# A change to a kernel

A Trainium2 kernel in raw Bass. Each change is traced through the code before it is run; then its result is given, and at the end why.

## The inputs

From the reference program:

~~~python
kernel_name = 'mk_seq_postln_d1_jaxref_r8_9aef4d'
~~~

The reference program's inputs, by name, type and shape:

~~~text
L0_attn_x: float32 [2, 2048, 128]
L0_attn_Wq: float32 [128, 512]
L0_attn_Wk: float32 [128, 512]
L0_attn_Wv: float32 [128, 128]
L0_attn_Wb: float32 [128, 4]
L0_attn_Wg: float32 [128, 128]
L0_attn_Wo: float32 [128, 128]
L0_attn_norm_w: float32 [32]
L0_ffn_gate_w: float32 [8, 128]
L0_ffn_w1: float32 [8, 128, 448]
L0_ffn_w2: float32 [8, 448, 128]
L0_ffn_w3: float32 [8, 128, 448]
~~~

## The kernel

This version passes the check below. Parts that the changes do not touch are left out, as marked.

~~~python
from contextlib import ExitStack
import numpy as np
import concourse.bass as bass
from concourse import mybir
F32 = mybir.dt.float32
F32R = mybir.dt.float32r
BF16 = mybir.dt.bfloat16
I32 = mybir.dt.int32
U32 = mybir.dt.uint32
ALU = mybir.AluOpType
ACT = mybir.ActivationFunctionType
AX = mybir.AxisListType
P = 128
B, S, D = 2, 2048, 128
H, DK, DV = 4, 128, 32
E, F, TOPK = 8, 448, 2
CAP = int(S * TOPK / E * 1.25)
FC, FT = F // P, F % P
HID = 2 * FC + 1
NT = B * S // P
NP = NT // B
U = B * H
ROWS = B * E * CAP
SPARE = 4 * P
CT = CAP // P
HALF = CAP // 2
W = D + 2
EPS = 1e-5
LG = 4
XF, XR = 5, 5
SCALE = DK ** -0.5
BLK = 16 * 32 + 16
VW = H * DV + H
XW = D + E
# ... lines 35 to 41 stand in the diff
YR, AR, VR = 4, 4, 4
def order_of_fills():
    return [(kind, p - back, part) for p in range(NP + LAST) for kind, back, part in STEP_FILLS if 0 <= p - back < NP]
FILLS = order_of_fills()
PLACE = {f: i for i, f in enumerate(FILLS)}
def bank(kind, n, part=0):
    return PLACE[kind, n, part] % 3
def group_of(n):
    return n if n < 2 else n // 2 + 1
def chunks_in(q):
    return (q,) if q < 2 else (2 * q - 2, 2 * q - 1)
def rows_in(q):
    return slice(64 * q, 64 * q + 64) if q < 2 else slice(0, P)
def at_group(what, n):
    if 0 <= n < NP and n == chunks_in(group_of(n))[-1]:
        what(group_of(n))
def at(what, n, *rest):
    if 0 <= n < NP:
        what(n, *rest)
def wait(eng, sem, value):
    if isinstance(value, int) and value <= 0:
        return
    eng.wait_ge(sem, value)
def apart(eng):
    eng.nop(nofuse=True)
class Link:
    def __init__(self, eng, sem):
        self.eng, self.sem, self.n, self.off = eng, sem, 0, 0
    def mark(self, ins):
        ins.then_inc(self.sem, 1)
        self.n += 1
        return self.n + self.off
    def until(self, value):
        self.eng.wait_ge(self.sem, value)
    def __call__(self, ins):
        self.until(self.mark(ins))
# ... lines 78 to 98 left out
def flipped(k):
    return (XB, slice(0, YT * P), slice(0, YT * P)) if k == 0 else (REST, slice(256, 512), slice(YT * P, CAP))
def build(nc, x, xT, WkT, WqT, Wvb, Wg, Wo, norm_w, gateT, w13_in, w2, out):
    xs_d = nc.dram_tensor("slots_in", (ROWS + SPARE, W), F32, kind="Internal").ap()
    x1_d = nc.dram_tensor("x1_store", (NT * P + 2 * CAP, D), F32, kind="Internal").ap()
    ad_d = nc.dram_tensor("a_diag", (U * 4, 2 * BLK), F32, kind="Internal").ap()
    xi_d = nc.dram_tensor("inv16", (2, 2, U * P, 16), F32, kind="Internal").ap()
    bd_d = nc.dram_tensor("den_store", (2, P, U), F32, kind="Internal").ap()
# ... lines 107 to 109 left out
    with ctx:
        def sb(name, shape, dt=F32):
            return ctx.enter_context(nc.sbuf_tensor(name, shape, dt))
        def sem(name):
            return ctx.enter_context(nc.semaphore(name))
        ps = ctx.enter_context(nc.psum_tensor("ps", [P, 8, 512], F32))
# ... lines 116 to 139 left out
        Nq = sb("Nq", [P, H, D])
        wvb = sb("wvb", [P, VW])
        wg = sb("wg", [P, H * DV])
        wo0 = sb("wo0", [P, D])
        wox = sb("wox", [P, XW])
        woT = sb("woT", [P, P])
        rx = sb("rx", [P, XW])
        nw = sb("nw", [P, 1])
        gt = sb("gt", [P, E])
        xTs = sb("xTs", [P, B, S])
        xk = sb("xk", [P, B, NP, D])
        y = sb("y", [P, YR, B, H, P])
        gq = sb("gq", [P, 2, B, H, P])
        PT = sb("PT", [P, 2, U, P])
        V = sb("V", [P, VR, B, H * DV])
        G = sb("G", [P, 2 * P])
        Vk = sb("Vk", [P, 2, U, DV])
        silu = sb("silu", [P, 2, 2 * P])
        ssd = sb("ssd", [P, 3, U])
        lns = sb("lns", [P, U])
        sq = sb("sq", [P, 2, U])
        eb = sb("eb", [P, 2, B, H])
        eg = sb("eg", [P, 2 * P])
        lsg = sb("lsg", [P, 2 * P])
        sg = sb("sg", [P, 2 * P])
        ab = sb("ab", [P, 256])
        denb = sb("denb", [P, 16])
        denp = sb("denp", [P, 16])
        cden = sb("cden", [P, 16])
        c2b = sb("c2b", [P, 16])
        a16 = sb("a16", [P, 16, 16])
        xs = sb("xs", [P, 2, 16, 16])
        prod = sb("prod", [P, 240])
        xi = sb("xi", [P, 2, 2 * U, 32])
        xh = sb("xh", [P, 2, U, 16])
# ... lines 175 to 181 stand in the diff
        Zs = sb("Zs", [P, B, H * DV])
        KSt = sb("KSt", [P, B, P])
        R = sb("R", [P, U, DV])
        dT = sb("dT", [P, B, P])
        dl = sb("dl", [P, U, DV])
        o = sb("o", [P, 2 * P])
        osq = sb("osq", [P, 2 * P])
        osl = sb("osl", [P, 2 * P])
        oln = sb("oln", [P, 2 * P])
        orms = sb("orms", [P, 2 * P])
        og = sb("og", [P, 2 * P])
        bst = sb("bst", [P, 2, 6])
        mv = sb("mv", [P, 2, 2])
        ve = sb("ve", [P, 2])
        vl = sb("vl", [P, 2])
        rstd = sb("rstd", [P, 2])
        x1 = sb("x1", [P, 2, B, TOPK, W])
        lg = sb("lg", [P, 2, E])
        v8 = sb("v8", [P, 2, 8])
        i8 = sb("i8", [P, 2, 8], U32)
        nm = sb("nm", [P, 2])
        e8 = sb("e8", [P, 2, 8])
        es = sb("es", [P, 2])
        idxf = sb("idxf", [P, 2, TOPK])
        oh = sb("oh", [P, 2, TOPK, E])
        M = sb("M", [P, 2, B, E], BF16)
        pr = sb("pr", [P, 2, TOPK, E])
        cnt = sb("cnt", [P, 4])
        sc = sb("sc", [P, 4])
        sl = sb("sl", [P, 4])
        sv = sb("sv", [P, 4])
        rs = sb("rs", [P, 2])
        wv = sb("wv", [P, 2, TOPK])
        slot = sb("slot", [P, 2, 4], U32)
        w13 = sb("w13", [P, 2, 2, F])
# ... lines 217 to 230 left out
        A = hb[:].rearrange("p a c t -> p (a c t)")[:, 0:AR * U * P].rearrange("p (r u t) -> p r u t", r=AR, u=U)
# ... lines 232 to 255 left out
        setup_dve = sem("setup_dve")
# ... lines 257 to 291 left out
        z64_out = sem("z64_out")
        w64_mm = sem("w64_mm")
        t64_out = sem("t64_out")
# ... lines 295 to 297 left out
        z128_out = sem("z128_out")
# ... lines 299 to 311 left out
        o_out = sem("o_out")
        sum_mm = sem("sum_mm")
        orms_out = sem("orms_out")
# ... lines 315 to 358 left out
        def tiles_of(g):
            return slice(LG * g, LG * g + LG)
# ... lines 361 to 369 left out
        def cols(n):
            return slice(n * P, n * P + P)
        @block.sync
        def _(sp):
# ... lines 374 to 386 left out
            def load_xk(k):
                some = slice(k * NP // XK_CHUNKS, (k + 1) * NP // XK_CHUNKS)
# ... lines 389 to 391 left out
            diagonal = ad_d.rearrange("b (r x) -> (b r) x", x=33)[:, 0:1].rearrange("(u p) o -> p u o", u=U)
# ... lines 393 to 408 left out
            def send_blocks(n):
# ... lines 410 to 415 left out
                for k in range(4):
                    sp.dma_start(ad_d[k::4, 0:1024].rearrange("u (r c) -> r u c", c=32),
                                 A[32 * k:32 * k + 32, n % AR, :, 32 * k:32 * k + 32]).then_inc(a_st, 16)
            def load_blocks(n):
                half = slice(64 * (n % 2), 64 * (n % 2) + 64)
# ... lines 421 to 467 left out
            for n in range(4):
# ... lines 469 to 472 left out
                else:
                    for k, tiles in enumerate((slice(0, YT), slice(YT, CT))):
# ... lines 475 to 505 left out
        def _(pe):
            mm = nc.tensor.matmul
# ... lines 508 to 516 left out
            def setup_keys():
                pe.wait_ge(wk_ld, 16)
                for h in range(H):
                    last = mm(ps[:, LV, D * h:D * h + D], wkT[:, h, :], wkT[:, h, :], start=True, stop=True)
                last.then_inc(setup_mm, 1)
            def setup_rest():
                pe.wait_ge(w_ld, 16 * (4 + H))
                for h in range(H):
                    last = mm(ps[:, ZA, D * h:D * h + D], wqT[:, h, :], wkT[:, h, :], start=True, stop=True)
                last.then_inc(setup_mm, 1)
                pe.wait_ge(consts_dve, 1)
                mm(ps[:, MB, 0:E], avg[:], gt[:], start=True, stop=True).then_inc(setup_mm, 1)
                pe.wait_ge(setup_dve, 1)
                pe.wait_ge(consts_pool, 2)
                nc.tensor.transpose(ps[:, OB, 0:P], wox[:, 0:D], ident[:]).then_inc(setup_mm, 1)
                pe.wait_ge(setup_dve, 3)
                mm(ps[:, OB, 256:256 + E], woT[:], rx[:, D:XW], start=True, stop=True).then_inc(setup_mm, 1)
            def products(to, whole, parts, n):
                if n < XF:
                    return mm(to, whole, xTs[:, :, cols(n)], start=True, stop=True)
                hi, lo = parts
                r = n % XR
                mm(to, hi, xhs[:, r], start=True, stop=False)
                mm(to, hi, xls[:, r], start=False, stop=False)
                return mm(to, lo, xhs[:, r], start=False, stop=True)
# ... lines 542 to 551 left out
            def values(n):
                to = free_bank("v", n)
                for b in range(B):
                    last = mm(ps[:, to, VW * b:VW * b + VW], xTs[:, b, cols(n)], wvb[:], start=True, stop=True)
                last.then_inc(fill_mm, 1)
            def key_key(n, b):
                pe.wait_ge(y_free, 2 * n + 2)
                to = free_bank("kk", n, b)
                mm(ps[:, to, :], xTs[:, b, cols(n)], y[:, n % YR, b].rearrange("p h t -> p (h t)"),
                   start=True, stop=True).then_inc(fill_mm, 1)
            def queries(n, g):
                if n == 0:
                    pe.wait_ge(setup_act, 2)
                to = free_bank("gq", n, g)
                for k in range(2):
                    last = products(ps[:, to, 256 * k:256 * k + 256].rearrange("p (b t) -> p b t", b=B),
                                    Nq[:, 2 * g + k, :], [w_[:, 2 * g + k, :] for w_ in Nqs], n)
                last.then_inc(fill_mm, 1)
            def key_query(n, b):
                pe.wait_ge(gq_out, 2 * n + 2)
                to = free_bank("kq", n, b)
                mm(ps[:, to, :], xTs[:, b, cols(n)], gq[:, n % 2, b].rearrange("p h t -> p (h t)"),
                   start=True, stop=True).then_inc(fill_mm, 1)
            def gate_in(n):
                to = free_bank("g", n)
                products(ps[:, to, 0:2 * P].rearrange("p (b t) -> p b t", b=B), wg[:], wgs, n).then_inc(fill_mm, 1)
            def z_32(n):
                pe.wait_ge(xh_out, n + 1)
                wait(pe, t128_out, n)
                apart(pe)
                for u in range(U):
                    for k in range(4):
                        s = slice(32 * k, 32 * k + 32)
                        last = mm(ps[s, LV, 16 * u:16 * u + 16], A[s, n % AR, u, s], xh[s, n % 2, u, :],
                                  start=True, stop=True)
                last.then_inc(z32_mm, 1)
            def w_32(n):
                pe.wait_ge(z32_out, n + 1)
                apart(pe)
                for u in range(U):
                    for k in range(4):
                        s = slice(32 * k, 32 * k + 32)
                        last = mm(ps[s, LV, 256 + 16 * u:256 + 16 * u + 16], xi[s, n % 2, u, :], z32[s, u, :],
                                  start=True, stop=True)
                last.then_inc(w32_mm, 1)
# ... lines 597 to 615 stand in the diff
                pe.wait_ge(tdiag_out, n + 1)
                pe.wait_ge(t64_out, n + 1)
                apart(pe)
# ... lines 619 to 625 stand in the diff
                pe.wait_ge(z128_out, n + 1)
                pe.wait_ge(x64_act, n + 1)
                pe.wait_ge(x64_dve, n + 1)
                apart(pe)
# ... lines 630 to 636 stand in the diff
                if p:
                    pe.wait_ge(zs_out, p)
                    pe.wait_ge(d_out, p)
                else:
                    pe.wait_ge(consts_dve, 1)
                apart(pe)
                for b in range(B):
                    for h in range(H):
                        last = mm(ps[DV * h:DV * h + DV, CB, P * b:P * b + P], Zs[:, b, DV * h:DV * h + DV],
                                  y[:, p % YR, b, h, :], start=True, stop=True)
                last.then_inc(ks_mm, 1)
            def turn_keys(p):
                pe.wait_ge(ks_out, p + 1)
                for b in range(B):
                    last = nc.tensor.transpose(ps[:, CB, 256 + P * b:256 + P * b + P], KSt[:, b, :], ident[:])
                last.then_inc(tr1_mm, 1)
            def deltas(p):
                pe.wait_ge(r_out, p + 1)
                pe.wait_ge(t128_out, p + 1)
                apart(pe)
                for u in range(U):
                    b, h = u // H, u % H
                    last = mm(ps[DV * h:DV * h + DV, CB, P * b:P * b + P], R[:, u, :], TT[:, u, :],
                              start=True, stop=True)
                last.then_inc(dT_mm, 1)
            def turn_deltas(p):
                pe.wait_ge(dT_out, p + 1)
                for b in range(B):
                    last = nc.tensor.transpose(ps[:, CB, 256 + P * b:256 + P * b + P], dT[:, b, :], ident[:])
                last.then_inc(tr2_mm, 1)
            def state_queries(p):
                wait(pe, orms_out, p)
                apart(pe)
                for b in range(B):
                    for h in range(H):
                        mm(ps[DV * h:DV * h + DV, OB, P * b:P * b + P], Zs[:, b, DV * h:DV * h + DV],
                           gq[:, p % 2, b, h, :], start=(b == 0), stop=False, skip_group_check=True)
            def new_state(p):
# ... lines 675 to 680 left out
                for b in range(B):
                    last = mm(ps[:, ZA, P * b:P * b + P], xk[:, b, p, :],
# ... lines 683 to 685 left out
            def outputs(p):
# ... lines 687 to 689 left out
                for u in range(U):
                    b, h = u // H, u % H
                    last = mm(ps[DV * h:DV * h + DV, OB, P * b:P * b + P], dl[:, u, :], PT[:, p % 2, u, :],
                              start=False, stop=True, skip_group_check=True)
                last.then_inc(o_mm, 1)
            def head_sums(p):
                pe.wait_ge(o_out, p + 1)
                mm(ps[:, OB, 256:512], heads[:], osq[:], start=True, stop=True).then_inc(sum_mm, 1)
            def project_x(p):
                if p:
                    pe.wait_ge(x1_ready, p)
                else:
                    pe.wait_ge(setup_dve, 4)
                for b in range(B):
                    mm(ps[:, MB, XW * b:XW * b + XW], xTs[:, b, cols(p)], rx[:], start=(b == 0), stop=False,
                       skip_group_check=True)
            def project(p):
                pe.wait_ge(og_out, p + 1)
                for b in range(B):
                    last = mm(ps[:, MB, XW * b:XW * b + XW], og[:, P * b:P * b + P], wox[:], start=False, stop=True,
                              skip_group_check=True)
                last.then_inc(proj_mm, 1)
            def count(p):
                if p:
                    mm(ps[:, ZA, 256:256 + B * E], rest[:], M[:, 1 - p % 2].rearrange("p b e -> p (b e)"),
# ... lines 715 to 717 left out
                mm(ps[:, ZA, 256:256 + B * E], tri[:], M[:, p % 2].rearrange("p b e -> p (b e)"),
                   start=False, stop=True, skip_group_check=True).then_inc(cum_mm, 1)
            def keep_on(n):
                for _ in range(n):
                    mm(ps[:, CB, 0:P], ident[:], ident[:], start=True, stop=True)
            setup_keys()
            pe.wait_ge(wv_ld, 16)
            pe.wait_ge(setup_act, 1)
            for p in range(NP + LAST):
                at(values, p - 1)
                at(turn_keys, p - 5)
                at(key_key, p - 1, 0)
                at(z_128, p - 5)
                at(project, p - 6)
                if p == NP + 5:
                    keep_on(9)
                at(key_query, p - 5, 1)
                at(w_128, p - 5)
                at(gate_in, p - 4)
                at(queries, p - 4, 0)
                at(deltas, p - 5)
                at(state_queries, p - 5)
                at(queries, p - 4, 1)
                at(turn_deltas, p - 5)
                at(key_key, p - 1, 1)
                if p == 1:
                    setup_rest()
                at(count, p - 6)
                if p == NP + 5:
                    keep_on(36)
                if p == 4:
                    keep_on(22)
                at(z_32, p - 4)
                at(outputs, p - 5)
                at(project_x, p - 5)
                at(keys, p, 0)
                at(w_32, p - 4)
                at(new_state, p - 5)
                at(key_query, p - 4, 0)
                at(z_64, p - 4)
                at(state_keys, p - 4)
                at(head_sums, p - 5)
                at(keys, p, 1)
                at(w_64, p - 4)
            def turn_tile(par, i):
                at, cols, _ = flipped(i // YT)
                to = cols.start + P * (i % YT)
                return nc.tensor.transpose(ps[:, at, to:to + P], xe[:, par, i, 0:D], ident[:])
            def flip_first():
                for k, tiles in enumerate((range(YT), range(YT, CT))):
                    pe.wait_ge(xe_first[k], 16)
                    for i in tiles:
                        last = turn_tile(0, i)
                    last.then_inc(xeT_mm if k else xeT_first, 1)
            def flip(n, par):
                pe.wait_ge(xe_ld[par], 8 * n + 8 * par)
                pe.wait_ge(xl_ready, 2 * n)
                wait(pe, ye_ready, CT * (n - 1))
                for i in range(CT):
                    last = turn_tile(par, i)
                last.then_inc(xeT_mm, 1)
            def hidden(n, e, we, par, first=False):
                pe.wait_ge(wl_ready, 2 * e + 2)
                if not first:
                    pe.wait_ge(xl_ready, 2 * n + 2)
                wh = w13h[:, we].rearrange("p k f -> p (k f)")
                wl = w13l[:, we].rearrange("p k f -> p (k f)")
                for s in range(8):
                    c1, c3, g = chunks_of(s)
                    cols = slice(HALF * g, HALF * g + HALF)
                    if first and s % 4 == 0:
                        pe.wait_ge(xl_ready, 1 + g)
                    for k, c in enumerate((c1, c3)):
                        if c is None:
                            continue
                        fill = fill_of(s) + k
                        old, m = (fill - 5, n) if fill >= 5 else (10 + fill if fill < 4 else 9, n - 1)
                        group, first = filled_by(old)
                        if first:
                            wait(pe, hs_ready, 8 * m + group + 1)
                        else:
                            wait(pe, h_ready, 8 * m + group + 1)
                        for t, (w_, x_) in enumerate(((wh, xeTh), (wh, xeTl), (wl, xeTh))):
                            last = mm(ps[:, HB[fill % 5], 0:HALF], w_[:, P * c:P * c + P], x_[:, par, cols],
                                      start=(t == 0), stop=(t == 2))
                    last.then_inc(h_mm, 1)
            def down(n, e, we, par, ahead=True):
# ... lines 805 to 807 left out
                def result(i, chunks, first, stop):
                    for c in chunks:
                        last = mm(result_at(i), hb[:, par, c, P * i:P * i + P], w2s[:, we, c, :],
# ... lines 811 to 819 left out
                for i in range(HALF // P):
                    for j in (i, YT + i):
                        rows_ = slice(0, FT) if j < YT else slice(FT, P)
                        last = mm(result_at(j), hb[rows_, par, FC, P * j:P * j + P], w2s[rows_, we, FC, :],
# ... lines 824 to 847 left out
        def _(act):
            link = Link(act, link_act)
            af = nc.scalar.activation
# ... lines 851 to 854 left out
            def keys_out(n, g):
                src = filled("y", n, g)
                wait(act, ks_mm, n - YR + 1)
                af(y[:, n % YR, :, 2 * g:2 * g + 2, :].rearrange("p b h t -> p h b t"),
                   ps[:, src, :].rearrange("p (h b t) -> p h b t", h=2, b=B), ACT.Copy).then_inc(y_free, 1)
            def values_out(n):
# ... lines 861 to 863 left out
                af(eb[:, n % 2], both[:, :, H * DV:VW], ACT.Exp, scale=-1.0).then_inc(den_out, 1)
                wait(act, vk_out, n - VR + 1)
                af(V[:, n % VR], both[:, :, 0:H * DV], ACT.Copy).then_inc(v_out, 1)
            def key_key_out(n, b):
                src = filled("kk", n, b)
                wait(act, z128_mm, n - AR + 1)
                af(A[:, n % AR, H * b:H * b + H, :], ps[:, src, :].rearrange("p (h t) -> p h t", h=H),
                   ACT.Copy).then_inc(a_out, 1)
            def queries_out(n, g):
                src = filled("gq", n, g)
                wait(act, o_mm, n - 1)
                af(gq[:, n % 2, :, 2 * g:2 * g + 2, :].rearrange("p b h t -> p h b t"),
                   ps[:, src, :].rearrange("p (h b t) -> p h b t", h=2, b=B), ACT.Copy).then_inc(gq_out, 1)
            def gate_out(n):
                src = filled("g", n)
                wait(act, silu_out, n)
                af(G[:], ps[:, src, 0:2 * P], ACT.Copy)
                af(eg[:], ps[:, src, 0:2 * P], ACT.Exp, scale=-1.0).then_inc(g_out, 1)
            def gate_sigmoid(n):
                act.wait_ge(g_out, n + 1)
                link(af(lsg[:], eg[:], ACT.Ln, bias=one[:]))
                af(sg[:], lsg[:], ACT.Exp, scale=-1.0).then_inc(sg_out, 1)
            def key_norms(n):
                act.wait_ge(ss_ld, 16 * n + 16)
                wait(act, vk_out, n - 1)
                link(af(lns[:], ssd[:, n % 3], ACT.Ln, bias=tiny[:]))
                af(sq[:, n % 2], lns[:], ACT.Exp, scale=0.5).then_inc(sq_out, 1)
            def deltas_out(p):
                act.wait_ge(dT_mm, p + 1)
                af(dT[:], ps[:, CB, 0:256].rearrange("p (b t) -> p b t", b=B), ACT.Copy).then_inc(dT_out, 1)
            def deltas_turned(p):
                act.wait_ge(tr2_mm, p + 1)
                wait(act, o_mm, p)
                af(dl[:].rearrange("p u d -> p (u d)"), ps[:, CB, 256:512], ACT.Copy).then_inc(d_out, 1)
            def t_diag(n):
                act.wait_ge(x32_out, n + 1)
                wait(act, dT_mm, n)
                for k in range(4):
                    s = slice(32 * k, 32 * k + 32)
                    last = af(TT[s, :, 32 * k:32 * k + 32], x32T[s, n % 2], ACT.Copy)
                last.then_inc(tdiag_out, 1)
            def x64_diag(n):
                wait(act, w128_mm, n)
                for b in range(B):
                    for k in range(2):
                        s = slice(32 * k, 32 * k + 32)
                        last = af(x64[64 * b + 32 * k:64 * b + 32 * k + 32, :, 32 * k:32 * k + 32],
                                  x32[s, H * b:H * b + H, :], ACT.Copy)
                last.then_inc(x64_act, 1)
# ... lines 913 to 924 stand in the diff
                act.wait_ge(o_mm, p + 1)
                wait(act, og_out, p)
                af(osq[:], ps[:, OB, 0:2 * P], ACT.Square)
                af(o[:], ps[:, OB, 0:2 * P], ACT.Copy).then_inc(o_out, 1)
            def head_norms(p):
                act.wait_ge(sum_mm, p + 1)
                link(af(oln[:], ps[:, OB, 256:512], ACT.Ln, scale=1.0 / DV, bias=eps[:]))
                af(orms[:], oln[:], ACT.Exp, scale=-0.5).then_inc(orms_out, 1)
            def x1_rstd(p):
                act.wait_ge(ve_out, p + 1)
                link(af(vl[:], ve[:], ACT.Ln))
                af(rstd[:], vl[:], ACT.Exp, scale=-0.5).then_inc(rstd_out, 1)
            def softmax(p):
                act.wait_ge(nm_out, p + 1)
                for j in range(2):
                    last = af(e8[:, j, :], v8[:, j, :], ACT.Exp, scale=rstd[:, j:j + 1], bias=nm[:, j:j + 1],
                              accum_out=es[:, j:j + 1])
                last.then_inc(e8_out, 1)
            def w_high(e, we, k):
                act.wait_ge(ew_ld[we], 8 * e + 16 - 8 * we)
                wait(act, h_mm, 16 * (e - 1))
                af(w13h[:, we, k, :], w13[:, we, k, :], ACT.Copy).then_inc(wh_ready, 1)
            def clear(p, i):
                k = 6 * (p - 6) + i - 2
                if 0 <= k < XS_ZEROS:
                    act.dma_start(xs_d[k * 8 * P:(k + 1) * 8 * P, :].rearrange("(p r) d -> p (r d)", p=P),
                                  zeros[:]).then_inc(xs_zero, 16)
                if k == XS_ZEROS:
                    act.dma_start(xs_d[ROWS:ROWS + SPARE, :].rearrange("(p r) d -> p (r d)", p=P),
                                  zeros[:, 0:SPARE // P * W]).then_inc(xs_zero, 16)
            def x_high(n):
                act.wait_ge(xT_ld[n * XT_CHUNKS // NP], 16)
                if n >= XF + XR:
                    act.wait_ge(fill_mm, PLACE["gq", n - XR, 1] + 1)
                af(xhs[:, n % XR], xTs[:, :, cols(n)], ACT.Copy).then_inc(xh_made, 1)
            def weights_high():
                af(Mks[0], Mk[:], ACT.Copy)
                af(wgs[0], wg[:], ACT.Copy)
                af(Nqs[0], Nq[:], ACT.Copy).then_inc(split_act, 1)
            act.wait_ge(setup_mm, 1)
            af(Mk[:].rearrange("p h d -> p (h d)"), ps[:, LV, :], ACT.Copy).then_inc(setup_act, 1)
            for p in range(NP + LAST):
                at(key_key_out, p - 3, 0)
                at(z128_copy, p - 7)
                at(t128_copy, p - 7)
                at(x1_rstd, p - 8)
                at(queries_out, p - 6, 0)
                at(deltas_out, p - 7)
                at(gate_out, p - 6)
                at(deltas_turned, p - 7)
                at(key_key_out, p - 3, 1)
                if p == 3:
                    act.wait_ge(consts_dve, 1)
                    act.wait_ge(setup_mm, 2)
                    af(Nq[:].rearrange("p h d -> p (h d)"), ps[:, ZA, :], ACT.Copy, scale=SCALE).then_inc(setup_act, 1)
                    act.wait_ge(consts_pool, 1)
                at(softmax, p - 8)
                at(gate_sigmoid, p - 6)
                at(key_norms, p - 5)
                clear(p, 0)
                at(queries_out, p - 6, 1)
                if p == 6:
                    act.wait_ge(setup_act, 2)
                    weights_high()
                clear(p, 1)
                at(outputs_out, p - 7)
                at(t_diag, p - 6)
                clear(p, 2)
                if p - 7 == NP - 1:
                    w_high(0, 0, 0)
                at(keys_out, p - 2, 0)
                at(head_norms, p - 7)
                if p - 7 == NP - 1:
                    w_high(0, 0, 1)
                clear(p, 3)
                at(keys_out, p - 2, 1)
                at(x64_diag, p - 6)
                clear(p, 4)
                at(values_out, p - 2)
                if p > XF:
                    at(x_high, p - 1)
                clear(p, 5)
            def turn_first():
                for k in (0, 1):
                    act.wait_ge(xeT_mm if k else xeT_first, 1)
                    at, cols, to = flipped(k)
                    af(xeTh[:, 0, to], ps[:, at, cols], ACT.Copy).then_inc(xeT_ready, 1)
            def turn(n, par):
                act.wait_ge(xeT_mm, n + 1)
                wait(act, h_mm, 8 * (n - 1))
                for k in (1, 0):
                    at, cols, to = flipped(k)
                    af(xeTh[:, par, to], ps[:, at, cols], ACT.Copy).then_inc(xeT_ready, 1)
            def gate(n, s):
                act.wait_ge(h_mm, 8 * n + s + 1)
                wait(act, h_ready, 8 * n + s - 3)
                src, to = (slice(0, P), slice(0, P)) if s % 4 else (slice(0, FT), slice(FT, P))
                af(hs[to, s % 4, :], ps[src, HB[fill_of(s) % 5], 0:HALF], ACT.Silu).then_inc(hs_ready, 1)
            def y_out(n, par):
                wait(act, y_back[par], CT * (8 * n - 8 * par))
                act.wait_ge(row_ready, n + 1)
                for i in range(CT):
                    if i in (0, YT):
                        act.wait_ge(y_mm, 2 * n + 1 + i // YT)
                    af(ye[:, par, i, :], result_at(i), ACT.Identity,
                       scale=gs[:, par, i:i + 1]).then_inc(ye_ready, 1)
            def unit(e, we, par, ahead=True):
                n = 2 * e + par
                for s in range(8):
                    gate(n, s)
                    if ahead and s == 5:
                        w_high(e + 1, 1 - we, par)
# ... lines 1037 to 1050 left out
            def normal(g):
                act.wait_ge(scale_ready, place_of(g, BY_ACT))
                for t in range(SCALED[g]):
                    rows = rows_l[:, LG * g + t, :]
                    last = af(rows, rows, ACT.Identity, scale=rstd_l[:, g, t:t + 1], bias=off_l[:, g, t:t + 1])
                last.then_inc(last_ready, 1)
            def root(g):
                act.wait_ge(var_ready, g + 1)
                link(af(ln_l[:, g], ve_l[:, g], ACT.Ln))
                af(rstd_l[:, g], ln_l[:, g], ACT.Exp, scale=-0.5).then_inc(rstd_ready, 1)
# ... lines 1061 to 1068 left out
        def _(dve):
            link = Link(dve, link_dve)
            v = nc.vector
            for t in (TT, xi, Zs, x64):
# ... lines 1073 to 1080 left out
            link(v.tensor_scalar(high[:], pcol[:], 1.0 / 16, None, ALU.mult))
            link(v.tensor_scalar(low[:], high[:], -1.0, 1.0, ALU.mult, ALU.add))
            link(v.tensor_copy(pcol[:], pidx[:]))
            for k in range(4):
                link(v.tensor_scalar(spare[:, k:k + 1], pcol[:], float(ROWS + P * k), None, ALU.add))
                link(v.tensor_scalar(shift[:, k:k + 1], spare[:, k:k + 1], -1.0, float(k // TOPK * CAP - 1),
                                     ALU.mult, ALU.add))
            for k in range(2 * CT):
                v.tensor_scalar(spare_y[:, k // CT, k % CT:k % CT + 1], pcol[:], float(NT * P + P * k), None, ALU.add)
            v.tensor_copy(tri[:], upper[:])
            v.tensor_scalar(rest[:], upper[:], -1.0, 1.0, ALU.mult, ALU.add)
            v.tensor_copy(rx[:, 0:D], ident[:]).then_inc(consts_dve, 1)
            def prepare():
                dve.wait_ge(w_ld, 16 * (4 + H))
                v.tensor_scalar(wox[:, 0:D], wo0[:], nw[:], None, ALU.mult).then_inc(setup_dve, 1)
                dve.wait_ge(setup_mm, 3)
                v.tensor_tensor(rx[:, D:XW], gt[:], ps[:, MB, 0:E], ALU.subtract).then_inc(setup_dve, 1)
                dve.wait_ge(setup_mm, 4)
                v.tensor_copy(woT[:], ps[:, OB, 0:P]).then_inc(setup_dve, 1)
                dve.wait_ge(setup_mm, 5)
                v.tensor_copy(wox[:, D:XW], ps[:, OB, 256:256 + E]).then_inc(setup_dve, 1)
            def inverse_in(n):
                dve.wait_ge(xi_ld[n % 2], 16 * (n // 2) + 16)
                wait(dve, z32_mm, n - 1)
                wait(dve, z64_mm, n - 1)
                wait(dve, tdiag_out, n - 1)
                v.tensor_scalar(x32T[:, n % 2, :, 0:16], xi[:, n % 2, U:2 * U, 0:16], low[:], None, ALU.mult)
                v.tensor_scalar(xh[:, n % 2], xi[:, n % 2, U:2 * U, 0:16], high[:], None, ALU.mult).then_inc(xh_out, 1)
            def z32_copy(n):
                dve.wait_ge(z32_mm, n + 1)
                wait(dve, w32_mm, n)
                v.tensor_scalar(z32[:], ps[:, LV, 0:128].rearrange("p (u c) -> p u c", u=U), low[:], None,
                                ALU.mult).then_inc(z32_out, 1)
            def x32_copy(n):
                dve.wait_ge(w32_mm, n + 1)
                dve.wait_ge(xh_out, n + 1)
                link(v.tensor_tensor(x32T[:, n % 2, :, 16:32], xh[:, n % 2],
                                     ps[:, LV, 256:384].rearrange("p (u c) -> p u c", u=U), ALU.subtract))
                wait(dve, w64_mm, n)
                wait(dve, x64_act, n)
                v.transpose(x32[:].rearrange("p u c -> p (u c)"),
# ... lines 1122 to 1145 stand in the diff
                v.tensor_copy(KSt[:], ps[:, CB, 0:256].rearrange("p (b t) -> p b t", b=B)).then_inc(ks_out, 1)
            def residues(p):
                dve.wait_ge(tr1_mm, p + 1)
                dve.wait_ge(vk_out, p + 1)
                wait(dve, dT_mm, p)
                v.tensor_tensor(R[:], Vk[:, p % 2], ps[:, CB, 256:512].rearrange("p (u d) -> p u d", u=U),
                                ALU.subtract).then_inc(r_out, 1)
            def state_copy(p):
                dve.wait_ge(z_mm, p + 1)
                v.tensor_copy(Zs[:], ps[:, ZA, 0:256].rearrange("p (b c) -> p b c", b=B)).then_inc(zs_out, 1)
            def scale_blocks(q):
                n, r = chunks_in(q)[-1], rows_in(q)
                for m in chunks_in(q):
                    dve.wait_ge(den_ld[m % 2], 16 * (m // 2) + 16)
                link(v.tensor_scalar(denp[r], denb[r], 1.0, None, ALU.add))
                dve.wait_ge(ab_ld, 16 * n + 16)
                link(v.scalar_tensor_tensor(out=cden[r], in0=ab[r, 0:256:17], scalar=1e-12, in1=denp[r], op0=ALU.add,
                                            op1=ALU.mult))
                if q > 1:
                    dve.wait_ge(solved, q - 1)
                    dve.wait_ge(xi_st, 16 * (n - 1))
                link(v.reciprocal(c2b[r], cden[r]))
                v.tensor_tensor(a16[r], ab[r].rearrange("p (r c) -> p r c", c=16), bc(c2b[r], 2, 16), ALU.mult)
                v.tensor_tensor(xs[r, 0], id16[r], bc(c2b[r], 2, 16), ALU.mult).then_inc(c2_out, 1)
            def solve_first():
                dve.wait_ge(c2_out, 1)
                r = rows_in(0)
                for j in range(15):
                    m = 15 - j
                    pr_ = prod[r, 0:m * (j + 1)].rearrange("p (i c) -> p i c", c=j + 1)
                    link(v.tensor_tensor(pr_, bc(a16[r, j + 1:, j], 2, j + 1), bc(xs[r, 0, j, 0:j + 1], 1, m), ALU.mult))
                    link(v.tensor_tensor(xs[r, 0, j + 1:, 0:j + 1], xs[r, 0, j + 1:, 0:j + 1], pr_, ALU.subtract))
                v.tensor_copy(xs[r, 1], xs[r, 0].rearrange("p r c -> p c r")).then_inc(solved_first, 1)
            def masked(n, b):
                dve.wait_ge(fill_mm, PLACE["kq", n, b] + 1)
                wait(dve, o_mm, n - 1)
                v.tensor_tensor(PT[:, n % 2, H * b:H * b + H, :],
                                ps[:, bank("kq", n, b), :].rearrange("p (h t) -> p h t", h=H),
                                bc(upper[:], 1, H), ALU.mult).then_inc(pt_out, 1)
            def gated_values(p):
                dve.wait_ge(o_out, p + 1)
                dve.wait_ge(silu_out, p + 1)
                v.tensor_tensor(osl[:], o[:], silu[:, p % 2], ALU.mult).then_inc(osl_out, 1)
            def gated_out(p):
                dve.wait_ge(osl_out, p + 1)
                dve.wait_ge(orms_out, p + 1)
                v.tensor_tensor(og[:], osl[:], orms[:], ALU.mult).then_inc(og_out, 1)
            def rows_of(b):
                return ps[:, MB, XW * b:XW * b + D]
            def normalise(p):
# ... lines 1196 to 1198 left out
                logits = link.mark(v.tensor_copy(lg[:], ps[:, MB, 0:2 * XW].rearrange("p (j c) -> p j c", j=2)[:, :, D:XW]))
# ... lines 1200 to 1219 left out
            def offsets(p):
                dve.wait_ge(rstd_out, p + 1)
                v.scalar_tensor_tensor(out=nm[:], in0=v8[:, :, 0], scalar=-1.0, in1=rstd[:], op0=ALU.mult,
                                       op1=ALU.mult).then_inc(nm_out, 1)
            def x1_out(p, which=range(2)):
# ... lines 1225 to 1229 left out
                for j in which:
                    last = v.tensor_scalar(x1[:, p % 2, j, :, 0:D], bc(rows_of(j), 1, TOPK), mv[:, j, 0:1],
                                           rstd[:, j:j + 1], ALU.subtract, ALU.mult)
                if 1 in which:
                    last.then_inc(x1_ready, 1)
            def place(p):
                dve.wait_ge(cum_mm, p + 1)
                acc = ps[:, ZA, 256:256 + B * E].rearrange("p (j e) -> p j e", j=B)
                v.tensor_tensor(pr[:], oh[:], bc(acc, 2, TOPK), ALU.mult).then_inc(acc_read, 1)
# ... lines 1239 to 1241 left out
                link(v.scalar_tensor_tensor(out=sl[:], in0=idxf[:].rearrange("p j k -> p (j k)"), scalar=float(B * CAP),
                                            in1=sc[:], op0=ALU.mult, op1=ALU.add))
                link(v.scalar_tensor_tensor(out=sv[:], in0=cnt[:], scalar=float(CAP), in1=sl[:], op0=ALU.is_le,
                                            op1=ALU.mult))
# ... lines 1246 to 1248 left out
                link(v.tensor_tensor(wv[:], e8[:, :, 0:TOPK], bc(rs[:], 2, TOPK), ALU.mult))
                v.scalar_tensor_tensor(out=x1[:, p % 2, :, :, D + 1], in0=cnt[:].rearrange("p (j k) -> p j k", j=B),
                                       scalar=float(CAP), in1=wv[:], op0=ALU.is_le,
                                       op1=ALU.mult).then_inc(slot_ready, 1)
# ... lines 1253 to 1304 left out
            def gated(n, par, s):
# ... lines 1306 to 1309 left out
                rows_ = slice(0, P) if c3 else slice(FT, P)
                at = HB[(fill_of(s) + (1 if c3 else 0)) % 5]
                to = rows_ if c3 or g else slice(0, FT)
                v.tensor_tensor(hb[to, par, c, HALF * g:HALF * g + HALF], ps[rows_, at, 0:HALF], hs[rows_, s % 4, :],
                                ALU.mult).then_inc(h_ready, 1)
            def rows(n, par, first=False):
# ... lines 1316 to 1323 left out
                link(v.tensor_tensor(row_k[:], row_m[:], filled_s[:], ALU.mult))
# ... lines 1325 to 1359 left out
            def offset(g):
                dve.wait_ge(rstd_ready, g + 1)
                v.scalar_tensor_tensor(out=off_l[:, g], in0=mv_l[:, g, :, 0], scalar=-1.0, in1=rstd_l[:, g],
                                       op0=ALU.mult, op1=ALU.mult).then_inc(scale_ready, 1)
# ... lines 1364 to 1373 left out
            def normal(g):
                dve.wait_ge(rstd_ready, g + 1)
                apart(dve)
                for t in range(SCALED[g], LG):
                    rows = rows_l[:, LG * g + t, :]
                    last = v.tensor_scalar(rows, rows, mv_l[:, g, t, 0:1], rstd_l[:, g, t:t + 1],
                                           ALU.subtract, ALU.mult)
# ... lines 1381 to 1391 left out
        def _(pool):
# ... lines 1393 to 1414 left out
            def solve(q):
                pool.wait_ge(c2_out, q + 1)
                r = rows_in(q)
                for j in range(15):
                    m = 15 - j
                    pr_ = prod[r, 0:m * (j + 1)].rearrange("p (i c) -> p i c", c=j + 1)
                    link(g.tensor_tensor(pr_, bc(a16[r, j + 1:, j], 2, j + 1), bc(xs[r, 0, j, 0:j + 1], 1, m), ALU.mult))
# ... lines 1422 to 1440 left out
            def silu_of(n):
                pool.wait_ge(sg_out, n + 1)
                wait(pool, og_out, n - 1)
                g.tensor_tensor(silu[:, n % 2], G[:], sg[:], ALU.mult).then_inc(silu_out, 1)
            def scaled_values(n):
# ... lines 1446 to 1448 left out
                g.tensor_tensor(Vk[:, n % 2], V[:, n % VR].rearrange("p j (h d) -> p (j h) d", h=H),
                                bc(sq[:, n % 2], 2, DV), ALU.mult).then_inc(vk_out, 1)
# ... lines 1451 to 1478 left out
            for n in BY_POOL:
                pool.wait_ge(rstd_ready, n + 1)
                apart(pool)
                for t in range(SCALED[n], LG):
                    rows = rows_l[:, LG * n + t, :]
                    last = g.tensor_scalar(rows, rows, mv_l[:, n, t, 0:1], rstd_l[:, n, t:t + 1],
                                           ALU.subtract, ALU.mult)
# ... lines 1486 to 1509 left out
~~~

## The check

Each version is built for the chip and then run in the instruction-level simulator with its race detector on. The run must end, and the outputs must be finite and agree with the reference within bounds. A version can fail by a data race, a semaphore race, a deadlock, NaN or inf, wrong values, a read of memory that it has not written, or a refusal by the build. The simulator fills memory that was never written with NaN and refuses most reads of bytes that still belong to an earlier tile.

## Change 1, to the kernel above

~~~diff
--- before.py
+++ after.py
@@ -35,7 +35,7 @@
 XS_ZEROS = ROWS // P // 8
 XT_CHUNKS = 4
 XK_CHUNKS = 4
-LV, ZA, CB, OB, MB = 3, 4, 5, 6, 7
+LV, OB, ZA, CB, MB = 3, 4, 5, 6, 7
 STEP_FILLS = (("v", 1, 0), ("kk", 1, 0), ("kq", 5, 1), ("g", 4, 0), ("gq", 4, 0), ("gq", 4, 1), ("kk", 1, 1),
               ("y", 0, 0), ("kq", 4, 0), ("y", 0, 1))
 LAST = 9
@@ -175,7 +175,7 @@
         z32 = sb("z32", [P, U, 16])
         x32T = sb("x32T", [P, 2, U, 32])
         x32 = sb("x32", [P, U, 32])
-        z64 = sb("z64", [P, U, 32])
+        z64 = sb("z64", [P, H, 32])
         x64 = sb("x64", [P, H, 64])
         z128 = sb("z128", [P, H, 64])
         TT = sb("TT", [P, U, P])
@@ -597,19 +597,26 @@
             def z_64(n):
                 pe.wait_ge(x32_out, n + 1)
                 apart(pe)
-                for u in range(U):
+                for h in range(H):
                     for m in range(2):
                         s, t = slice(64 * m, 64 * m + 32), slice(64 * m + 32, 64 * m + 64)
-                        last = mm(ps[s, LV, 32 * u:32 * u + 32], A[t, n % AR, u, s], x32T[t, n % 2, u, :],
+                        mm(ps[s, LV, 256 + 32 * h:288 + 32 * h], A[t, n % AR, h, s], x32T[t, n % 2, h, :],
+                           start=True, stop=True)
+                        last = mm(ps[t, LV, 256 + 32 * h:288 + 32 * h], A[s, n % AR, H + h, t], x32[s, H + h, :],
                                   start=True, stop=True)
                 last.then_inc(z64_mm, 1)
             def w_64(n):
                 pe.wait_ge(z64_out, n + 1)
+                if n:
+                    pe.wait_ge(o_out, n)
+                else:
+                    pe.wait_ge(setup_dve, 4)
                 apart(pe)
-                for u in range(U):
+                for h in range(H):
                     for m in range(2):
-                        s = slice(64 * m, 64 * m + 32)
-                        last = mm(ps[s, LV, 256 + 32 * u:256 + 32 * u + 32], x32[s, u, :], z64[s, u, :],
+                        s, t = slice(64 * m, 64 * m + 32), slice(64 * m + 32, 64 * m + 64)
+                        mm(ps[s, LV, 32 * h:32 * h + 32], x32[s, h, :], z64[s, h, :], start=True, stop=True)
+                        last = mm(ps[s, OB, 32 * h:32 * h + 32], z64[t, h, :], x32T[t, n % 2, H + h, :],
                                   start=True, stop=True)
                 last.then_inc(w64_mm, 1)
             def z_128(n):
@@ -619,7 +626,7 @@
                 for h in range(H):
                     for b in range(B):
                         u, s = H * b + h, slice(64 * b, 64 * b + 64)
-                        last = mm(ps[s, LV, 64 * h:64 * h + 64], A[64:128, n % AR, u, 0:64], TT[64:128, u, 64:128],
+                        last = mm(ps[s, LV, 256 + 64 * h:320 + 64 * h], A[64:128, n % AR, u, 0:64], TT[64:128, u, 64:128],
                                   start=True, stop=True)
                 last.then_inc(z128_mm, 1)
             def w_128(n):
@@ -630,7 +637,7 @@
                 for h in range(H):
                     for b in range(B):
                         s = slice(64 * b, 64 * b + 64)
-                        last = mm(ps[s, LV, 256 + 64 * h:256 + 64 * h + 64], x64[s, h, :], z128[s, h, :],
+                        last = mm(ps[s, LV, 64 * h:64 * h + 64], x64[s, h, :], z128[s, h, :],
                                   start=True, stop=True)
                 last.then_inc(w128_mm, 1)
             def state_keys(p):
@@ -913,12 +920,12 @@
             def z128_copy(n):
                 act.wait_ge(z128_mm, n + 1)
                 wait(act, w128_mm, n)
-                af(z128[:], ps[:, LV, 0:256].rearrange("p (h c) -> p h c", h=H), ACT.Copy).then_inc(z128_out, 1)
+                af(z128[:], ps[:, LV, 256:512].rearrange("p (h c) -> p h c", h=H), ACT.Copy).then_inc(z128_out, 1)
             def t128_copy(n):
                 act.wait_ge(w128_mm, n + 1)
                 for b in range(B):
                     last = af(TT[0:64, H * b:H * b + H, 64:128],
-                              ps[64 * b:64 * b + 64, LV, 256:512].rearrange("p (h c) -> p h c", h=H), ACT.Copy,
+                              ps[64 * b:64 * b + 64, LV, 0:256].rearrange("p (h c) -> p h c", h=H), ACT.Copy,
                               scale=-1.0)
                 last.then_inc(t128_out, 1)
             def outputs_out(p):
@@ -1122,24 +1129,22 @@
                             x32T[:, n % 2].rearrange("p u c -> p (u c)")).then_inc(x32_out, 1)
             def z64_copy(n):
                 dve.wait_ge(z64_mm, n + 1)
-                for m in range(2):
-                    s = slice(64 * m, 64 * m + 32)
-                    last = v.tensor_copy(z64[s], ps[s, LV, 0:256].rearrange("p (u c) -> p u c", u=U))
-                last.then_inc(z64_out, 1)
+                v.tensor_scalar(z64[:], ps[:, LV, 256:384].rearrange("p (h c) -> p h c", h=H), -1.0, None,
+                                ALU.mult).then_inc(z64_out, 1)
             def t64_copy(n):
                 dve.wait_ge(w64_mm, n + 1)
                 wait(dve, dT_mm, n)
                 for m in (1, 0):
                     s = slice(64 * m, 64 * m + 32)
-                    last = v.tensor_scalar(TT[s, :, 64 * m + 32:64 * m + 64],
-                                           ps[s, LV, 256:512].rearrange("p (u c) -> p u c", u=U), -1.0, None, ALU.mult)
+                    last = v.tensor_copy(
+                        TT[s, :, 64 * m + 32:64 * m + 64].rearrange("p (b h) c -> p b h c", b=B),
+                        ps[s, LV:OB + 1, 0:128].rearrange("p b (h c) -> p b h c", h=H))
                 last.then_inc(t64_out, 1)
             def x64_turned(n):
-                dve.wait_ge(t64_out, n + 1)
                 wait(dve, w128_mm, n)
-                for u in range(U):
-                    b, h = u // H, u % H
-                    last = v.transpose(x64[64 * b + 32:64 * b + 64, h, 0:32], TT[0:32, u, 32:64])
+                for b in range(B):
+                    last = v.transpose(x64[64 * b + 32:64 * b + 64, :, 0:32],
+                                       ps[0:32, (LV, OB)[b], 0:128].rearrange("p (h c) -> p h c", h=H))
                 last.then_inc(x64_dve, 1)
             def keys_read(p):
                 dve.wait_ge(ks_mm, p + 1)
~~~

### Trace

1. Hunks in order.
 - Constants: LV, OB, ZA, CB, MB become banks 3, 4, 5, 6, 7 (OB moves from 6 to 4, ZA from 4 to 5, CB from 5 to 6).
 - `z64` shrinks from [P, 8, 32] to [P, 4, 32].
 - `z_64`: heads of batch 0 land on rows `s`, heads of batch 1 on rows `t`, in LV 256:384.
 - `w_64`: batch 0 goes to LV 0:128, batch 1 to OB 0:128. New waits are `o_out >= n`, or `setup_dve >= 4` at n = 0.
 - `z_128` writes LV 256:512 and `w_128` writes LV 0:256. `z128_copy` and `t128_copy` follow.
 - `z64_copy` negates LV 256:384 into all partitions.
 - `t64_copy` reads two banks at once.
 - `x64_turned` transposes directly from LV/OB and drops its `t64_out` wait.

2. Is the algebra of batch 1 right? Let X be the 32-block inverse, x32 = X and x32T = X^T. The old code gives z = A[t,s]^T X_t^T and w = X_s^T z, and then negates. New batch 1 gives z = A[s,t]^T X_s. A is a full copy of the key-key product. `Mk` is built as wkT^T wkT, so it is symmetric and A[s,t]^T = A[t,s]. Then `z64[t, h, :]` against `x32T[t, n % 2, H + h, :]` gives X_s^T A[t,s]^T X_t^T, the same block. The sign moves from `t64_copy` to `z64_copy`, once. Both batches agree with the old values up to rounding.

3. Are all of z64's bytes produced? For m=0, s=0:32 and t=32:64; for m=1, s=64:96 and t=96:128. Each h writes both, so `ps[:, LV, 256:384]` is filled on 128 partitions before `z64_mm`. `z64_copy` covers it. Closed.

4. Do TensorE row tiles collide? In `z_64`, quadrants 0, 1, 2, 3 are written from row tiles 1, 0, 3, 2, one row tile per bank × quadrant. In `w_64`, quadrant 0 of LV comes from row tile 0 and quadrant 0 of OB from row tile 1, which are different banks. By the measured bank × quadrant rule of the Trainium skill's PSUM page, neither is a collision. The use of OB serves exactly this.

5. Operand shapes. `ps[s, LV:OB + 1, 0:128]` needs adjacent banks, and 3 and 4 are adjacent. Source and target are both [32, 2, 4, 32]. The output partitions 64m:64m+32 match. The transpose reads [32, 4, 32] from PSUM and writes `x64[64b+32:64b+64, :, 0:32]`, four 32×32 blocks of fp32 with an SBUF output. VectorE may read PSUM. The Trainium skill does not say whether a 3-D pattern is refused for this transpose, so a small risk remains.

6. LV reuse. `z_64(n)` overwrites 256:384, the output of `w_32(n)`. It waits `x32_out`, which follows the linked subtraction that read it. `w_64(n)` overwrites 0:128, read by `z32_copy`, and `w_32` already waited `z32_out`. `w_128(n)` overwrites 0:256 after `x64_dve >= n + 1`. `z_32(n+1)` waits `t128_out >= n + 1`. The bytes are ordered.

7. `x32T` is now read by `w_64(n)` as well. `inverse_in(n+2)` waits `z64_mm >= n + 1`, which does not cover `w_64(n)`. `x32_copy(n+1)` and `t64_copy(n)` on the same queue wait `w64_mm >= n + 1`, and either closes it if called before `inverse_in(n+2)`. The call order of DVE is left out, so this stays open but is likely closed.

8. Does dropping `t64_out` leave `x64_turned` unsynchronised with its PSUM input? The old body waited for `t64_out >= n + 1`, raised by the same engine, so `t64_copy(n)` had to be called first or the passing code would hang. The diff changes no call order. `t64_copy(n)` waited `w64_mm >= n + 1`, so the input is ready.

9. May `z_128(n)` write LV while `x64_turned(n)` reads LV? `z_128` waits `tdiag_out >= n + 1` and `t64_out >= n + 1`. Both can be met while the transpose, which comes after `t64_copy`, is running. The bytes differ (256:512 against 0:128), but quadrant 0 of bank 3 is shared. Only `w_128` waits `x64_dve`. On PE, between `w_64(n)` and `z_128(n)` come `values`, `turn_keys(n)` and `key_key`. `turn_keys(n)` waits `ks_out >= n + 1`, which helps only if `keys_read(n)` is called after `x64_turned(n)`. That order is left out. No printed wait orders the pair directly.

10. OB: who else is in bank 4 at `w_64(n)`? At PE step p = n+4 the order is `outputs(n-1)`, …, `z_64(n)`, `state_keys(n)`, `head_sums(n-1)`, `keys(p, 1)`, `w_64(n)`. `head_sums(n-1)` writes `ps[:, OB, 256:512]` and raises `sum_mm` to n. `head_norms(n-1)` on ACT then reads those columns on all 128 partitions and raises `orms_out` to n. `w_64(n)` waits `z64_out >= n + 1` and `o_out >= n`. The latter was already met by `head_sums(n-1)`, whose own wait is `o_out >= n`, so it adds no order past that point.

11. Trip n=1 at p=5: `head_sums(0)` raises `sum_mm` to 1, then `keys(5, 1)`, then `w_64(1)` writes OB 0:128 in quadrants 0 and 2. `head_norms(0)` may be reading OB 256:512 in the same quadrants. Does `keys(5, 1)` hold PE back? Its fill is three places after the `("kk",1,1)` fill, emptied by `key_key_out(4, 1)` in ACT step 7. In that step `key_key_out(p - 3, 1)` precedes `head_norms(p - 7)`, so it does not. The middle trip n=8 (p=12, ACT step 14) and last trip n=15 (p=19, ACT step 21) look the same.

12. Could `z64_out` carry the order? Only if DVE calls `gated_out(n-1)`, which waits `orms_out >= n`, before `z64_copy(n)`. PE issues `z_64(n)` ahead of `head_sums(n-1)`, so the natural DVE order is the opposite. The actual order is left out. `state_queries(p)` shows the guard this bank had: `wait(pe, orms_out, p)` stands before it writes columns 0:256, although `head_norms` reads 256:512. `w_64` now enters the bank earlier than that guard. `t64_copy(n)` reads OB on DVE and can meet the same ACT read. The Trainium skill's PSUM page counts read against read, and disjoint columns, as a collision within one bank × quadrant.

13. At n=0, `setup_dve >= 4` follows the last setup read of OB. `setup_rest` runs at p=1 and `w_64(0)` at p=4. Closed.

14. Accumulation bits: `w_64` clears OB in quadrants 0 and 2 after `outputs(n-1)` closed its group. `state_queries(n)` starts afresh at b=0, after `w_128`'s `x64_dve` wait. Closed.

15. The bank renumbering may also touch `HB`, `XB`, `REST` and `result_at`, whose definitions are left out. No finding.

16. Weighing: values, coverage and byte overlaps close. What remains is bank sharing. First is bank 4, TensorE in `w_64(n)` against ACT in `head_norms(n-1)`, where `o_out` stands where `orms_out` would be needed. Second is bank 3, `z_128(n)` against `x64_turned(n)`. Only unseen DVE order could close them. The forecast is a PSUM bank conflict, with moderate confidence.

Verdict before the run: it fails with a data race (chance of passing: 36 in 100).

### Result

The version failed with a data race.

~~~text
PsumBankConflict: PSUM bank conflict (core 0): PE WRITE(ps) and the earlier DVE READ(ps) both use PSUM bank 3, partitions 0-31, and nothing orders them: the earlier instruction is DVE instruction #90 and engine PE is only synchronized with DVE instructions through #89.
Prior Instruction I-7879 : DVE StreamTranspose out=[dt.float32@x64_set+8192:[[256, 32], [64, 4], [1, 32]]] in=[dt.float32@ps_set+1536:[[4096, 32], [1, 128]]] 
Current Instruction I-874 :  PE Matmult out=[dt.float32@ps_set+1792:[[4096, 64], [1, 64]]] in=[dt.float32@TT_set+65600:[[1024, 64], [1, 64]], dt.float32@hb_set+327680:[[5120, 64], [1, 64]]] start_tensor_calc=True stop_tensor_calc=True tile_size=(64, 64) tile_position=(64, 0) 
~~~

## Trying a fix

Step 9 found it: DVE #90 is `x64_turned(0)` reading LV columns 0:128, while `z_128(0)` writes 256:512 knowing DVE only through #89. `z_128` needs `x64_dve`. Steps 10 to 12 name the same slip in bank 4, where `w_64` needs `orms_out`.

~~~diff
--- before.py
+++ after.py
@@ -609,5 +609,5 @@
                 pe.wait_ge(z64_out, n + 1)
                 if n:
-                    pe.wait_ge(o_out, n)
+                    pe.wait_ge(orms_out, n)
                 else:
                     pe.wait_ge(setup_dve, 4)
@@ -623,4 +623,5 @@
                 pe.wait_ge(tdiag_out, n + 1)
                 pe.wait_ge(t64_out, n + 1)
+                pe.wait_ge(x64_dve, n + 1)
                 apart(pe)
                 for h in range(H):
~~~

With `x64_dve`, both transposes end before `z_128` enters bank 3; with `orms_out`, `head_norms(n-1)` ends before `w_64(n)` and DVE's reads of bank 4. Neither wait looks circular: #90 apparently follows `t64_copy` directly, and ACT needs nothing from `w_64(n)` before `head_norms(n-1)`. Remaining risks are the left-out uses of renumbered banks and the order that protects `x32T`. A pass is likely. Chance of passing: 82 in 100.

The patched version passed the check.

The pass confirms the two waits together: neither was run alone, no message showed a bank-4 fault, and the patched version was not run on a chip. The patch cures the reported fault and keeps the change. `z_128` gives up overlap with the transposes, and `w_64` with `head_norms`. The `x64_dve` wait in `w_128` is now redundant. That `x64_turned(0)` follows `t64_copy(0)` directly was read from the message's instruction numbers, since their calls are left out.

## Why change 1 failed

The rule, from the message and the Trainium skill's PSUM page, is that two engines must be ordered per bank × quadrant, even on different columns. Before the change, the transpose read `TT[0:32, u, 32:64]` in SBUF, so `t64_out` covered the last DVE read of this result in PSUM.

A chip can be harmed too: by that page, overlapping accesses raise `PSUM_COLLISION` and colliding reads return wrong data. That was not run.

The trace in hindsight. The forecast was right. Step 9 decided it: it named this pair, bank 3 and the missing `x64_dve` wait before `z_128`.

Step 16 put bank 4 first, but the message names bank 3. On PE, `z_128(0)` is issued near the start of step p = 5, while `w_64(1)`, the first bank-4 suspect, is issued at the end of that step.

The result settles that `turn_keys` did not order the reported pair, and that the 3-D transpose of step 5 was built. Steps 7, 9 and 12 rested on left-out DVE call order, so step 16 went further than step 7 when it said that byte overlaps close. Step 11 is false for the last trip: NP is 16, so `at(keys, p, 1)` does nothing at p = 19 and no fill stands there, though its finding that `keys` does not hold PE back is not weakened.

The bank-4 fault of steps 10 to 12 is likely but unproven by these runs. The patched version closes it in any case, since its `w_64` waits `pe.wait_ge(orms_out, n)`.

To carry over. When an instruction's input moves from SBUF to PSUM, recheck that the read is ordered against every other engine's accesses to that bank and quadrant, before it and after it, whatever the columns. A semaphore raised by the preceding instruction on the reader's queue does not cover the new read.
